# A change to a kernel

A Trainium2 kernel in raw Bass. Each change is traced through the code before it is run; then its result is given, and at the end why.

## The inputs

From the reference program:

~~~python
kernel_name = 'mk_seq_postln_d1_jaxref_r4_2d740a'
_drawn_inputs = setup_inputs
def setup_inputs(seed: int=0):
    np.random.seed(seed)
    _w = jnp.asarray
    def _L0_attn_setup():
        import jax, jax.numpy as jnp
        import numpy as np
        B, T, C = (2, 512, 512)
        NH, NKV, HD = (16, 8, 64)
        SOFTCAP = 50.0
        ROPE_BASE = 10000.0
        def _rotate_half(x):
            x1, x2 = (x[..., :x.shape[-1] // 2], x[..., x.shape[-1] // 2:])
            return jnp.concatenate((-x2, x1), axis=-1)
        def _rope_cos_sin(t, head_dim, dtype):
            inv_freq = 1.0 / ROPE_BASE ** (jnp.arange(0, head_dim, 2, dtype=jnp.int32).astype(jnp.float32) / head_dim)
            pos = jnp.arange(t, dtype=jnp.float32)
            freqs = pos[:, None] * inv_freq[None, :]
            emb = jnp.concatenate((freqs, freqs), axis=-1)
            return (jnp.cos(emb).astype(dtype)[None, None], jnp.sin(emb).astype(dtype)[None, None])
        key = jax.random.key(seed)
        ks = jax.random.split(key, 5)
        s = 0.02
        return {'X': jax.random.normal(ks[0], (B, T, C), dtype=jnp.float32), 'Wq': jax.random.normal(ks[1], (C, NH * HD), dtype=jnp.float32) * s, 'Wk': jax.random.normal(ks[2], (C, NKV * HD), dtype=jnp.float32) * s, 'Wv': jax.random.normal(ks[3], (C, NKV * HD), dtype=jnp.float32) * s, 'Wo': jax.random.normal(ks[4], (NH * HD, C), dtype=jnp.float32) * s}
    _L0_attn_in = _L0_attn_setup()
    def _L0_ffn_setup():
        import jax, jax.numpy as jnp
        import numpy as np
        EPS = 1e-07
        def per_token_quant_int8(x, eps=EPS):
            absmax = jnp.max(jnp.abs(x), axis=-1, keepdims=True)
            scale = jnp.maximum(absmax, eps) / 127.0
            q = jnp.clip(jnp.round(x / scale), -128, 127).astype(jnp.int8)
            return (q, scale)
        key = jax.random.key(seed)
        k1, k2, k3, k4 = jax.random.split(key, 4)
        B, S, IN, OUT = (4, 1024, 512, 512)
        x = jax.random.normal(k1, (B, S, IN), dtype=jnp.float32)
        weight = jax.random.randint(k2, (OUT, IN), -127, 128, dtype=jnp.int32).astype(jnp.int8)
        w_scale = jax.random.uniform(k3, (OUT, 1), dtype=jnp.float32) * 0.01 + 0.0001
        bias = jax.random.normal(k4, (OUT,), dtype=jnp.float32)
        return {'x': x, 'weight': weight, 'w_scale': w_scale, 'bias': bias}
    _L0_ffn_in = _L0_ffn_setup()
    _d = {'L0_attn_X': _L0_attn_in['X'], 'L0_attn_Wq': _L0_attn_in['Wq'], 'L0_attn_Wk': _L0_attn_in['Wk'], 'L0_attn_Wv': _L0_attn_in['Wv'], 'L0_attn_Wo': _L0_attn_in['Wo'], 'L0_ffn_weight': _L0_ffn_in['weight'], 'L0_ffn_w_scale': _L0_ffn_in['w_scale'], 'L0_ffn_bias': _L0_ffn_in['bias']}
    _x0 = _d['L0_attn_X']
    _d['L0_attn_X'] = jax.random.normal(jax.random.fold_in(jax.random.key(seed), 1), (4, 1024, 512), dtype=_x0.dtype)
    del _x0
    return _d
def setup_inputs(seed=0):
    import zlib
    import numpy as np
    out = dict(_drawn_inputs(seed))
    spreads = {}
    factors = {'L0_attn_Wq': 8.0, 'L0_attn_Wk': 8.0}
    for name, (base, spread) in spreads.items():
        noise = np.random.default_rng([zlib.crc32(name.encode()), seed]).standard_normal(out[name].shape)
        drawn = base * np.exp(spread * noise) if base else spread * noise
        out[name] = jnp.asarray(drawn.astype(out[name].dtype))
    for name, factor in factors.items():
        out[name] = (out[name] * factor).astype(out[name].dtype)
    return out
~~~

## The kernel

This version passes the check below.

~~~python
from contextlib import ExitStack
import numpy as np
import concourse.bass as bass
from concourse import mybir
ALU = mybir.AluOpType
ACT = mybir.ActivationFunctionType
F32 = mybir.dt.float32
F32R = mybir.dt.float32r
BF16 = mybir.dt.bfloat16
F16 = mybir.dt.float16
I8 = mybir.dt.int8
I32 = mybir.dt.int32
AX_X = mybir.AxisListType.X
P = 128
NH, NKV, HD = 16, 8, 64
SOFTCAP = 50.0
SCORE_SCALE = 256.0 ** -0.5
ROPE_BASE = 10000.0
QUANT_EPS, LN_EPS = 1e-7, 1e-5
ROUND = 12582912.0
def attention_block(
    nc: bass.Bass,
    X: bass.AP,
    X_T: bass.AP,
    Wq: bass.AP,
    Wk: bass.AP,
    Wv: bass.AP,
    Wo: bass.AP,
    ffn_weight_T: bass.AP,
    ffn_w_scale: bass.AP,
    ffn_bias: bass.AP,
    rope_cos: bass.AP,
    rope_sin: bass.AP,
    out: bass.AP,
):
    B, T, C = X.shape
    NT = T // P
    KC = C // P
    REP = NH // NKV
    KO = NH * HD // P
    QKV = (REP + 2) * HD
    NQK = REP + 1
    ONE, LOW, VW = HD, HD + 1, 2 * HD + 1
    G = 4
    GQ = T // G
    assert (T, C, REP, HD, KC) == (1024, 512, 2, 64, 4)
    def whole(c):
        return [[(c, kt)] for kt in range(2 * c + 1)]
    SCORE_BANKS = whole(0) + [[(0, 1), (1, 3)]] + whole(1) + whole(2) + [[(2, 5), (3, 7)]] + whole(3)
    NS = len(SCORE_BANKS) // 2
    def strips(s):
        found = []
        for i in range(2):
            for n, (c, kt) in enumerate(SCORE_BANKS[2 * s + i]):
                late = kt == 2 * c + 1
                found.append((c, kt, i * 512 + n * GQ, c * GQ + late * P, P if late else GQ))
        return found
    def diagonals(s):
        found = []
        for i in range(2):
            for n, (c, kt) in enumerate(SCORE_BANKS[2 * s + i]):
                if kt == 2 * c:
                    found.append((i * 512, 2, GQ))
                elif kt == 2 * c + 1 and n == 0:
                    found.append((i * 512, 4, P))
        return found
    LAST_TILE = [max(s for s in range(NS) if any(f[0] == c for f in strips(s))) for c in range(G)]
    MASKS = [len(diagonals(s)) for s in range(NS)]
    POOL_LOW = [s % 2 == 1 for s in range(NS)]
    PRING = 3
    XRING = 3
    XU = 4
    XW = T // XU
    FRING = 3
    wo_scratch = nc.dram_tensor("wo_split", [P, 2 * KO * C], F32, kind="Internal").ap()
    x_rows = X.rearrange("b (t p) c -> b t p c", p=P)
    x_cols = X_T.rearrange("b (k p) (u c) -> b u p k c", p=P, c=XW)
    out_rows = out.rearrange("b (t p) c -> b t p c", p=P)
    with ExitStack() as ctx:
        place = {}
        def sb(name, shape, dt=F32):
            place[name] = nc.sbuf_base
            return ctx.enter_context(nc.sbuf_tensor(name, shape, dt))
        def over(name, base, shape, dt, skip=0):
            return nc.alloc_sbuf_tensor_at(name, shape, dt, offset=place[base] + skip)
        def sem(name):
            return ctx.enter_context(nc.semaphore(name))
        w_split = sb("w_split", [P, 2, KC, NKV, QKV], F32R)
        xT = sb("xT", [P, 2, KC, T], F32R)
        x_raw = over("x_raw", "xT", [P, KC, T], F32, skip=4 * KC * T)
        y = sb("y", [P, NT, NH * HD])
        qkT = sb("qkT", [P, 2, 4, T], F32R)
        wo = over("wo", "qkT", [P, 2, KO, C], F32R)
        flat_y = y[:, :, :].rearrange("p a c -> p (a c)")
        raw_q, raw_k, raw_v = (flat_y[:, c0 * KC * HD:(c0 + n) * KC * HD].rearrange("p (k c) -> p k c", k=KC)
                               for c0, n in ((0, NH), (NH, NKV), (NH + NKV, NKV)))
        v = sb("v", [P, 2, NT, VW], F32R)
        y_his = over("y_his", "v", [P, 2, KO, P], F32R)
        y_lows = over("y_lows", "y", [P, NT, KO, P], F32R)
        probs = sb("probs", [P, PRING, T])
        prob_lo = over("prob_lo", "probs", [P, PRING, T], F32R)
        prob_hi = sb("prob_hi", [P, 2, T], F32R)
        sums = sb("sums", [P, 512])
        ffn_wT = sb("ffn_wT", [P, KC, C], BF16)
        cos = sb("cos", [P, NT, HD // 2])
        sin = sb("sin", [P, NT, HD // 2])
        ident = sb("ident", [P, P])
        ident16 = sb("ident16", [P, P], BF16)
        w_scale = sums[:, :]
        bias = sb("bias", [P, C])
        rot = sb("rot", [P, 2, NQK * HD])
        rot_sin = sb("rot_sin", [P, NQK * HD])
        x_in = sb("x_in", [P, XRING, C])
        z = over("z", "prob_hi", [P, 2, T], F32)[:, :, 0:C]
        q16 = over("q16", "prob_hi", [P, C], BF16, skip=4 * C)
        q16T = over("q16T", "prob_hi", [P, KC, P], BF16, skip=6 * C)
        f16 = over("f16", "prob_hi", [P, C], F16, skip=4 * (T + C))
        recip = sb("recip", [P, 2 * REP, 1])
        one = sb("one", [P, 1])
        stats = sb("stats", [P, 2, 6])
        mv = sb("mv", [P, 2, 2])
        veps = sb("veps", [P, 2])
        rstd = sb("rstd", [P, 2])
        shift = sb("shift", [P, 2])
        minus_half = sb("minus_half", [P, 1])
        eps = sb("eps", [P, 1])
        amax = sb("amax", [P, 2])
        in_scale = sb("in_scale", [P, 4])
        inv_scale = sb("inv_scale", [P, 1])
        blocks = probs[:, :, :].rearrange("p a (h c) -> p (a h) c", h=2)
        x1 = blocks[:, 0:2, :]
        ffn = blocks[:, 2:2 + FRING, :]
        q_big = blocks[:, 5, :]
        ps = ctx.enter_context(nc.psum_tensor("ps", [P, 8, 512], F32))
        S_BANK, PV_BANK, PROJ_BANK, TR_BANK = 0, 4, 6, 7
        scores = ps[:, 0:4, :].rearrange("p (a h) c -> p a (h c)", a=2)
        q16_ps = ps[:, PV_BANK, 0:C // 2].bitcast(BF16)
        ffn_ps = ps[:, PV_BANK + 1, :]
        w_loaded = [sem(f"w_loaded{k}") for k in range(KC)]
        w_hi_done = sem("w_hi_done")
        w_lo_done = sem("w_lo_done")
        wo_raw = sem("wo_raw")
        wo_hi_done = sem("wo_hi_done")
        wo_lo_done = sem("wo_lo_done")
        wo_stored = sem("wo_stored")
        wo_hi_loaded = sem("wo_hi_loaded")
        wo_lo_loaded = sem("wo_lo_loaded")
        ones_set = sem("ones_set")
        ffn_loaded = sem("ffn_loaded")
        ffn_cast = sem("ffn_cast")
        const_loaded = sem("const_loaded")
        bias_loaded = sem("bias_loaded")
        w_scale_loaded = sem("w_scale_loaded")
        const_zero = sem("const_zero")
        const_made = sem("const_made")
        xT_loaded = [sem(f"xT_loaded{u}") for u in range(XU)]
        x_loaded = [sem(f"x_loaded{s}") for s in range(XRING)]
        out_stored = [sem(f"out_stored{s}") for s in range(FRING)]
        xT_hi = sem("xT_hi")
        xT_lo = sem("xT_lo")
        projected = sem("projected")
        proj_read = sem("proj_read")
        rotated = sem("rotated")
        qk_turned = sem("qk_turned")
        qk_hi = sem("qk_hi")
        qk_ready = sem("qk_ready")
        scored = sem("scored")
        capped = sem("capped")
        exped = sem("exped")
        masked = sem("masked")
        pv_done = sem("pv_done")
        recip_done = sem("recip_done")
        rounded = sem("rounded")
        low_dve = sem("low_dve")
        low_pool = sem("low_pool")
        v_rounded = sem("v_rounded")
        sums_kept = sem("sums_kept")
        sums_turned = sem("sums_turned")
        group_out = sem("group_out")
        yT_turned = sem("yT_turned")
        yT_hi = sem("yT_hi")
        yT_lo = sem("yT_lo")
        o_done = sem("o_done")
        x1_done = sem("x1_done")
        stat1 = sem("stat1")
        mv1 = sem("mv1")
        veps1 = sem("veps1")
        rstd1 = sem("rstd1")
        shift1 = sem("shift1")
        z_done = sem("z_done")
        amax_done = sem("amax_done")
        floor_done = sem("floor_done")
        inv_done = sem("inv_done")
        q_big_done = sem("q_big_done")
        q_done = sem("q_done")
        q_turned = sem("q_turned")
        qT_ready = sem("qT_ready")
        acc_done = sem("acc_done")
        scaled = sem("scaled")
        biased = sem("biased")
        x2_done = sem("x2_done")
        stat2 = sem("stat2")
        mv2 = sem("mv2")
        veps2 = sem("veps2")
        rstd2 = sem("rstd2")
        shift2 = sem("shift2")
        normed = sem("normed")
        wait_passed = sem("wait_passed")
        def rows_upto(b, t):
            return b * NT + (t + 1)
        def x1_upto(b, t):
            return rows_upto(b, t) + 1
        def stores_upto(b, t):
            s = t % FRING
            return b * (16 * len(range(s, NT, FRING))) + 16 * (len(range(s, t + 1, FRING)) + 1)
        def scaled_before(b):
            return b * NT + 1
        def pairs_upto(b, j, t):
            return b * (NKV * NT) + (j * NT + t + 1)
        def splits_upto(b, j, t):
            return b * (NKV * NT // 2) + (j * NT + t + 1) // 2
        def scores_upto(b, g):
            return b * (NKV * NS) + (g + 1)
        def groups_upto(b, j, c):
            return b * (NKV * G) + (j * G + c + 1)
        def masks_upto(b, g):
            j, s = divmod(g, NS)
            return b * (NKV * sum(MASKS)) + (j * sum(MASKS) + sum(MASKS[:s + 1]))
        def lows_upto(b, g):
            j, s = divmod(g, NS)
            mine = [p == POOL_LOW[s] for p in POOL_LOW]
            return b * (NKV * sum(mine)) + (j * sum(mine) + sum(mine[:s + 1]))
        def group_ps(c):
            return ps[:, PV_BANK + c % 2, 0:2 * REP * LOW].rearrange("p (n e) -> p n e", e=LOW)
        def x_arrived(eng, b, t):
            s = t % XRING
            eng.wait_ge(x_loaded[s], b * (16 * len(range(s, NT, XRING))) + 16 * (t // XRING + 1))
        def parts_upto(b, u):
            return b * XU + (u + 1)
        def proj_bank(j, t):
            return t % 4 if j == 0 else 2 if (j, t) == (1, 0) else PROJ_BANK
        def turned_qk(j, t):
            bank = TR_BANK - (t // 2 % 2 if j == 0 else 0)
            return ps[:, bank, :].rearrange("p (i n c) -> p i n c", i=2, n=2)
        def ffn_tile(t):
            return ffn[:, -t % FRING, :]
        def y_hi(t):
            return y_his[:, t % 2, :, :]
        def y_lo(t):
            return y_lows[:, t, :, :]
        def proj_in(j, k):
            if k < NT - 1:
                return (j + 1, k + 1) if j + 1 < NKV else None
            return (j + 2, 0) if k == NS - 1 and j + 2 < NKV else None
        def turn_in(j, k):
            return (j + 1, k) if j + 1 < NKV and k in range(1, NT, 2) else None
        def pv_in(j, k):
            return (j, k - 2) if k >= 2 else (j - 1, NS - 2 + k) if j > 0 else None
        def group_in(j, k):
            if k == 2 and j > 0:
                return (j - 1, G - 1)
            return (j, LAST_TILE.index(k - 3)) if k - 3 in LAST_TILE[:G - 1] else None
        def split_in(j, k):
            return k - 2 if j == NKV - 1 and 0 <= k - 2 < XU else None
        def next_rows_steps(work, tail, b, after):
            for u in range(NT + 2):
                if b is not None:
                    work(b, u)
                for step, t in tail.get(u, []):
                    step(after, t)
        block = ctx.enter_context(nc.Block())
        @block.sync
        def _(sp):
            def load_x(b, t):
                sp.dma_start(x_in[:, t % XRING, :], x_rows[b, t]).then_inc(x_loaded[t % XRING], 16)
            def load_x_turned(b, u):
                sp.dma_start(x_raw[:, :, u * XW:(u + 1) * XW], x_cols[b, u]
                             ).then_inc(xT_loaded[u], 16)
            def loads(b, more):
                for t in range(XRING):
                    sp.wait_ge(x1_done, x1_upto(b - 1, NT - 1))
                    load_x(b, t)
                if more:
                    sp.wait_ge(projected, pairs_upto(b, NKV - 1, NT - 1))
                    for u in range(XU):
                        load_x_turned(b + 1, u)
                sp.wait_ge(wo_stored, 32)
                sp.wait_ge(scored, scores_upto(b, (NKV - 1) * NS - 1))
                sp.dma_start(wo[:, 0, :, :].rearrange("p k n -> p (k n)").bitcast(F32),
                             wo_scratch[:, 0:KO * C]).then_inc(wo_hi_loaded, 16)
                sp.wait_ge(scored, scores_upto(b, NKV * NS - 1))
                sp.dma_start(wo[:, 1, :, :].rearrange("p k n -> p (k n)").bitcast(F32),
                             wo_scratch[:, KO * C:2 * KO * C]).then_inc(wo_lo_loaded, 16)
                sp.wait_ge(sums_turned, groups_upto(b, NKV - 1, G - 1))
                sp.dma_start(w_scale, ffn_w_scale.rearrange("n a -> (a n)").partition_broadcast(P)
                             ).then_inc(w_scale_loaded, 16)
                for t in range(XRING, NT):
                    sp.wait_ge(x1_done, x1_upto(b, t - XRING))
                    load_x(b, t)
            sp.sem_inc(x1_done, 1)
            sp.sem_inc(scaled, 1)
            load_x_turned(0, 0)
            for k in range(KC):
                rows = slice(k * P, (k + 1) * P)
                for raw, src in ((raw_q, Wq), (raw_k, Wk), (raw_v, Wv)):
                    sp.dma_start(raw[:, k, :], src[rows, :]).then_inc(w_loaded[k], 16)
            for u in range(1, XU):
                load_x_turned(0, u)
            sp.dma_start(cos[:, :, :], rope_cos.rearrange("(t p) c -> p t c", p=P)).then_inc(const_loaded, 16)
            sp.dma_start(sin[:, :, :], rope_sin.rearrange("(t p) c -> p t c", p=P)).then_inc(const_loaded, 16)
            sp.dma_start(probs[:, 0, :].bitcast(I32)[:, 0:KC * C // 4].rearrange("p (k c) -> p k c", k=KC),
                         ffn_weight_T.rearrange("(k p) c -> p k c", p=P)).then_inc(ffn_loaded, 16)
            sp.dma_start(bias[:, :], ffn_bias.partition_broadcast(P)).then_inc(bias_loaded, 16)
            sp.wait_ge(w_hi_done, KC)
            sp.wait_ge(w_lo_done, KC)
            sp.dma_start(flat_y[:, 0:KO * C].rearrange("p (k n) -> p k n", k=KO),
                         Wo.rearrange("(k p) n -> p k n", p=P)).then_inc(wo_raw, 16)
            sp.wait_ge(wo_hi_done, 1)
            sp.dma_start(wo_scratch[:, 0:KO * C], flat_y[:, KO * C:2 * KO * C]).then_inc(wo_stored, 16)
            sp.wait_ge(wo_lo_done, 1)
            sp.dma_start(wo_scratch[:, KO * C:2 * KO * C], flat_y[:, 0:KO * C]).then_inc(wo_stored, 16)
            with sp.Fori(0, B - 1) as b:
                loads(b, True)
            loads(B - 1, False)
        @block.tensor
        def _(pe):
            def project(b, j, t):
                if j == 0:
                    pe.wait_ge(xT_lo, parts_upto(b, t * P // XW))
                    if t == 0:
                        if isinstance(b, int) and b == 0:
                            pe.wait_ge(w_lo_done, KC)
                        else:
                            pe.wait_ge(yT_lo, rows_upto(b - 1, NT - 1))
                    if t >= 4:
                        pe.wait_ge(proj_read, pairs_upto(b, 0, t - 4))
                elif (j, t) == (1, 0):
                    pe.wait_ge(proj_read, pairs_upto(b, 0, NT - 2))
                else:
                    pe.wait_ge(proj_read, pairs_upto(b, j, t - 1))
                rows = slice(t * P, (t + 1) * P)
                for k in range(KC):
                    for a, w in ((0, 0), (0, 1), (1, 0)):
                        mm = nc.tensor.matmul(ps[:, proj_bank(j, t), 0:QKV], xT[:, a, k, rows],
                                              w_split[:, w, k, j, :],
                                              start=(k == 0 and a == w == 0), stop=(k == KC - 1 and a == 1))
                mm.then_inc(projected, 1)
            def turn_qk(b, j, t):
                pe.wait_ge(rotated, pairs_upto(b, j, t))
                if (j, t) == (0, 1):
                    pe.wait_ge(x1_done, x1_upto(b - 1, NT - 1))
                elif j == 0 and t > 3:
                    pe.wait_ge(qk_ready, splits_upto(b, j, t - 4))
                elif j > 0:
                    pe.wait_ge(qk_ready, splits_upto(b, j, t - 2))
                turned = turned_qk(j, t)
                for i in range(2):
                    nc.tensor.transpose(turned[:, i, 0, :], rot[:, i, 0:REP * HD], ident[:, :])
                    mm = nc.tensor.transpose(turned[0:HD, i, 1, :], rot[:, i, REP * HD:NQK * HD], ident[:, :])
                mm.then_inc(qk_turned, 1)
            def score(b, j, s):
                g = j * NS + s
                if s == 0:
                    pe.wait_ge(qk_ready, splits_upto(b, j, NT - 1))
                if g == 1:
                    pe.wait_ge(proj_read, pairs_upto(b, 1, 0))
                if g >= 2:
                    pe.wait_ge(capped, scores_upto(b, g - 2))
                for c, kt, col, q0, n in strips(s):
                    keys = slice(kt * P, (kt + 1) * P)
                    for part in (0, 1):
                        mm = nc.tensor.matmul(
                            scores[:, g % 2, col:col + REP * n].rearrange("p (h q) -> p h q", h=REP),
                            qkT[:, j % 2, 2 + part, keys], qkT[:, j % 2, 0:REP, q0:q0 + n],
                            start=(part == 0), stop=(part == 1))
                mm.then_inc(scored, 1)
            def weigh(b, j, s):
                g = j * NS + s
                pe.wait_ge(low_pool if POOL_LOW[s] else low_dve, lows_upto(b, g))
                if s == 0:
                    pe.wait_ge(proj_read, pairs_upto(b, j, NT - 1))
                for c, kt, col, q0, n in strips(s):
                    first = (c, kt) == ((c, 0) if c % 2 == 0 else (c, 2 * c + 1))
                    if first and (j, c) == (0, 0):
                        pe.wait_ge(scaled, scaled_before(b))
                    if first and (j, c) >= (0, 2):
                        pe.wait_ge(group_out, groups_upto(b, j, c - 2))
                    for w0, w1, p in ((0, LOW, prob_hi), (0, LOW, prob_lo), (LOW, VW, prob_hi)):
                        sums_ps = ps[0:w1 - w0, PV_BANK + c % 2, :].rearrange("p (h q) -> p h q", h=REP)
                        ring = 2 if p is prob_hi else PRING
                        mm = nc.tensor.matmul(
                            sums_ps[:, :, GQ - n:GQ], v[:, j % 2, kt, w0:w1],
                            p[:, g % ring, col:col + REP * n].rearrange("p (h q) -> p h q", h=REP),
                            start=(first and w0 == 0 and p is prob_hi), stop=True, skip_group_check=True)
                mm.then_inc(pv_done, 1)
            def turn_sums(b, j, c):
                pe.wait_ge(sums_kept, groups_upto(b, j, c))
                for n in range(2 * REP):
                    mm = nc.tensor.transpose(group_ps(c)[:, n, :], sums[0:LOW, n * P:(n + 1) * P],
                                             ident[0:LOW, 0:LOW])
                mm.then_inc(sums_turned, 1)
            def turn_y(b, t):
                if t == 0:
                    pe.wait_ge(group_out, groups_upto(b, NKV - 1, G - 2))
                if t == (G - 1) * NT // G:
                    pe.wait_ge(group_out, groups_upto(b, NKV - 1, G - 1))
                if t < 2:
                    pe.wait_ge(capped, scores_upto(b, NKV * NS - 2 + t))
                if t >= 2:
                    pe.wait_ge(yT_lo, rows_upto(b, t - 2))
                for k in range(KO):
                    mm = nc.tensor.transpose(scores[:, t % 2, k * P:(k + 1) * P],
                                             y[:, t, k * P:(k + 1) * P], ident[:, :])
                mm.then_inc(yT_turned, 1)
            def project_out(b, t, half):
                bank = ps[:, PROJ_BANK + t % 2, :]
                products = [(k, a, w) for k in range(KO) for a, w in ((0, 0), (0, 1), (1, 0))]
                if t == 0:
                    products.sort(key=lambda p: p[2])
                    pe.wait_ge(wo_lo_loaded if half else wo_hi_loaded, b * 16 + 16)
                cut = (2 * KO if t == 0 else 3 * KO // 2)
                if half == 0:
                    pe.wait_ge(yT_lo, rows_upto(b, t))
                    if t >= 2:
                        pe.wait_ge(x1_done, x1_upto(b, t - 2))
                for n, (k, a, w) in list(enumerate(products))[cut if half else 0:None if half else cut]:
                    mm = nc.tensor.matmul(bank, (y_lo(t) if a else y_hi(t))[:, k, :], wo[:, w, k, :],
                                          start=(n == 0), stop=(n == 3 * KO - 1))
                if half:
                    mm.then_inc(o_done, 1)
            def turn_q(b, t):
                pe.wait_ge(q_done, rows_upto(b, t))
                for k in range(KC):
                    mm = nc.tensor.transpose(q16_ps[:, k * P:(k + 1) * P], q16[:, k * P:(k + 1) * P], ident16[:, :])
                mm.then_inc(q_turned, 1)
            def linear(b, t):
                pe.wait_ge(qT_ready, rows_upto(b, t))
                if t == 0:
                    pe.wait_ge(ffn_cast, 1)
                if t >= 1:
                    pe.wait_ge(scaled, 1 + rows_upto(b, t - 1))
                for k in range(KC):
                    mm = nc.tensor.matmul(ffn_ps, q16T[:, k, :], ffn_wT[:, k, :], start=(k == 0), stop=(k == KC - 1))
                mm.then_inc(acc_done, 1)
            def first_pair(b, u):
                if u >= 3 and u % 2 == 1:
                    turn_qk(b, 0, u - 2)
                if u < NT:
                    project(b, 0, u)
                if u == NT:
                    project(b, 1, 0)
            def attention(b):
                for j in range(NKV):
                    for k in range(NS):
                        score(b, j, k)
                        if k == 2 and (at := group_in(j, k)):
                            turn_sums(b, *at)
                        if at := proj_in(j, k):
                            project(b, *at)
                        if k != 2 and (at := group_in(j, k)):
                            turn_sums(b, *at)
                        if at := turn_in(j, k):
                            turn_qk(b, *at)
                        if at := pv_in(j, k):
                            weigh(b, *at)
                turn_y(b, 0)
                weigh(b, NKV - 1, NS - 2)
                project_out(b, 0, 0)
                weigh(b, NKV - 1, NS - 1)
                turn_y(b, 1)
                turn_sums(b, NKV - 1, G - 1)
                project_out(b, 0, 1)
            def row_phase(b):
                for t in range(1, NT):
                    if t + 1 < NT:
                        turn_y(b, t + 1)
                    if t >= 2:
                        turn_q(b, t - 2)
                    project_out(b, t, 0)
                    if t >= 2:
                        linear(b, t - 2)
                    project_out(b, t, 1)
            tail = {0: [(turn_q, NT - 2)], 2: [(linear, NT - 2)], 3: [(turn_q, NT - 1)], 4: [(linear, NT - 1)]}
            pe.wait_ge(const_made, 3)
            next_rows_steps(first_pair, {}, 0, None)
            with pe.Fori(0, B - 1) as b:
                attention(b)
                row_phase(b)
                next_rows_steps(first_pair, tail, b + 1, b)
            attention(B - 1)
            row_phase(B - 1)
            next_rows_steps(first_pair, tail, None, B - 1)
        @block.scalar
        def _(act):
            for k in range(KC):
                act.wait_ge(w_loaded[k], 48)
                for raw, c0, c1 in ((raw_q, 0, REP * HD), (raw_k, REP * HD, NQK * HD), (raw_v, NQK * HD, QKV)):
                    cp = nc.scalar.activation(w_split[:, 0, k, :, c0:c1],
                                              raw[:, k, :].rearrange("p (j c) -> p j c", j=NKV), ACT.Copy)
                cp.then_inc(w_hi_done, 1)
            def prepare_wo(*_):
                act.wait_ge(ffn_cast, 1)
                act.wait_ge(wo_raw, 16)
                act.wait_ge(w_lo_done, KC)
                nc.scalar.activation(flat_y[:, KO * C:2 * KO * C].bitcast(F32R), flat_y[:, 0:KO * C],
                                     ACT.Copy).then_inc(wo_hi_done, 1)
            def split_x(b, u):
                act.wait_ge(xT_loaded[u], b * 16 + 16)
                cols = slice(u * XW, (u + 1) * XW)
                nc.scalar.activation(xT[:, 0, :, cols], x_raw[:, :, cols], ACT.Copy).then_inc(xT_hi, 1)
            def round_qk(b, j, t):
                act.wait_ge(qk_turned, splits_upto(b, j, t))
                rows = slice((t - 1) * P, (t + 1) * P)
                for n, dst, src, part in ((0, 0, 0, 0), (1, 0, HD, 0), (2, 0, 0, 1), (2, HD, 0, 1)):
                    cp = nc.scalar.activation(
                        qkT[dst:dst + HD, j % 2, n, rows].rearrange("p (i c) -> p i c", i=2),
                        turned_qk(j, t)[src:src + HD, :, part, :], ACT.Copy)
                cp.then_inc(qk_hi, 1)
            def cap(b, g):
                act.wait_ge(scored, scores_upto(b, g))
                for s in {0: (), 1: (0, 2), 2: (1,)}.get(g, ()):
                    act.wait_ge(out_stored[s], stores_upto(b, s - FRING))
                if g >= PRING:
                    act.wait_ge(pv_done, scores_upto(b, g - PRING))
                nc.scalar.activation(probs[:, g % PRING, :], scores[:, g % 2, :], ACT.Tanh,
                                     scale=SCORE_SCALE / SOFTCAP).then_inc(capped, 1)
            def exponent(b, g):
                act.wait_ge(capped, scores_upto(b, g))
                nc.scalar.activation(probs[:, g % PRING, :], probs[:, g % PRING, :], ACT.Exp,
                                     scale=SOFTCAP).then_inc(exped, 1)
            def keep_sums(b, j, c):
                act.wait_ge(pv_done, scores_upto(b, j * NS + LAST_TILE[c]))
                if (j, c) == (0, 0):
                    act.wait_ge(scaled, scaled_before(b))
                else:
                    act.wait_ge(sums_turned, groups_upto(b, j, c - 1))
                nc.scalar.activation(sums[0:LOW, :], ps[0:LOW, PV_BANK + c % 2, :], ACT.Copy).then_inc(sums_kept, 1)
            def split_y(b, t):
                act.wait_ge(yT_turned, rows_upto(b, t))
                nc.scalar.activation(y_hi(t),
                                     scores[:, t % 2, :].rearrange("p (k n) -> p k n", k=KO),
                                     ACT.Copy).then_inc(yT_hi, 1)
            def norm1(b, t):
                act.wait_ge(shift1, rows_upto(b, t))
                if t >= 2:
                    act.wait_ge(x2_done, rows_upto(b, t - 2))
                nc.scalar.activation(z[:, t % 2, :], x1[:, t % 2, :], ACT.Identity, bias=shift[:, 0:1],
                                     scale=rstd[:, 0:1]).then_inc(z_done, 1)
            def norm2(b, t):
                act.wait_ge(shift2, rows_upto(b, t))
                nc.scalar.activation(ffn_tile(t), ffn_tile(t), ACT.Identity,
                                     bias=shift[:, 1:2], scale=rstd[:, 1:2]).then_inc(normed, 1)
            def store(b, t):
                act.wait_ge(normed, rows_upto(b, t))
                act.dma_start(out_rows[b, t], ffn_tile(t)).then_inc(out_stored[t % FRING], 16)
            def keep_q(b, t):
                act.wait_ge(q_turned, rows_upto(b, t))
                nc.scalar.activation(q16T[:, :, :].rearrange("p k n -> p (k n)"), q16_ps, ACT.Copy).then_inc(qT_ready, 1)
            def first_pair(b, u):
                if u >= 3 and u % 2 == 1:
                    round_qk(b, 0, u - 2)
            def attention(b, more):
                for j in range(NKV):
                    for k in range(NS):
                        g = j * NS + k
                        if at := group_in(j, k):
                            keep_sums(b, *at)
                        if k == NT - 1 and (at := turn_in(j, k)):
                            round_qk(b, *at)
                        cap(b, g)
                        if more and (u := split_in(j, k)) is not None:
                            split_x(b + 1, u)
                        exponent(b, g)
                        if k != NT - 1 and (at := turn_in(j, k)):
                            round_qk(b, *at)
                split_y(b, 0)
                keep_sums(b, NKV - 1, G - 1)
                split_y(b, 1)
            def row_phase(b):
                for t in range(1, NT):
                    if t + 1 < NT:
                        split_y(b, t + 1)
                    if t >= 4:
                        store(b, t - 4)
                    if t >= 2:
                        keep_q(b, t - 2)
                    if t >= 1:
                        norm1(b, t - 1)
                    if t >= 3:
                        norm2(b, t - 3)
            tail = {0: [(store, NT - 4), (keep_q, NT - 2)], 1: [(norm1, NT - 1), (norm2, NT - 3)],
                    2: [(store, NT - 3)], 3: [(keep_q, NT - 1)], 6: [(norm2, NT - 2)],
                    7: [(store, NT - 2)], NT + 1: [(norm2, NT - 1), (store, NT - 1)]}
            for s in range(FRING):
                act.sem_inc(out_stored[s], 16)
            for u in range(XU):
                split_x(0, u)
            next_rows_steps(first_pair, {6: [(prepare_wo, None)]}, 0, None)
            with act.Fori(0, B - 1) as b:
                attention(b, True)
                row_phase(b)
                next_rows_steps(first_pair, tail, b + 1, b)
            attention(B - 1, False)
            row_phase(B - 1)
            next_rows_steps(first_pair, tail, None, B - 1)
            for s in range(FRING):
                act.wait_ge(out_stored[s], stores_upto(B, s - FRING))
        @block.vector
        def _(dve):
            for k in range(KC):
                dve.wait_ge(w_hi_done, k + 1)
                for raw, c0, c1 in ((raw_q, 0, REP * HD), (raw_k, REP * HD, NQK * HD), (raw_v, NQK * HD, QKV)):
                    sub = nc.vector.tensor_tensor(
                        w_split[:, 1, k, :, c0:c1], raw[:, k, :].rearrange("p (j c) -> p j c", j=NKV),
                        w_split[:, 0, k, :, c0:c1].bitcast(F32), ALU.subtract)
                sub.then_inc(w_lo_done, 1)
            def split_x(b, u):
                dve.wait_ge(xT_hi, parts_upto(b, u))
                cols = slice(u * XW, (u + 1) * XW)
                nc.vector.tensor_tensor(xT[:, 1, :, cols], x_raw[:, :, cols],
                                        xT[:, 0, :, cols].bitcast(F32), ALU.subtract).then_inc(xT_lo, 1)
            def set_ones(b):
                if isinstance(b, int) and b == 0:
                    dve.wait_ge(const_made, 3)
                else:
                    dve.wait_ge(o_done, rows_upto(b - 1, NT - 1))
                nc.vector.tensor_copy(v[:, :, :, ONE:LOW], one[:, :].unsqueeze(1).unsqueeze(1).broadcast_to([P, 2, NT, 1])
                                      ).then_inc(ones_set, 1)
            def rope(b, j, t):
                n = j * NT + t
                dve.wait_ge(projected, pairs_upto(b, j, t))
                bank = ps[:, proj_bank(j, t), :]
                whole = bank[:, 0:NQK * HD]
                halves = whole.rearrange("p (h s d) -> p h s d", h=NQK, s=2)
                swapped = bass.AP(tensor=whole.tensor, offset=whole.offset + HD // 2,
                                  ap=[[8 * 512, P], [HD, NQK], [-(HD // 2), 2], [1, HD // 2]])
                cos_t = cos[:, t, :].unsqueeze(1).unsqueeze(1).broadcast_to([P, NQK, 2, HD // 2])
                sin_t = sin[:, t, :].unsqueeze(1).unsqueeze(1).broadcast_to([P, NQK, 2, HD // 2])
                turned = rot[:, t % 2, :].rearrange("p (h s d) -> p h s d", h=NQK, s=2)
                if (j, t) != (0, 0):
                    dve.wait_ge(rotated, pairs_upto(b, j, t - 1))
                sines = rot_sin[:, :].rearrange("p (h s d) -> p h s d", h=NQK, s=2)
                nc.vector.tensor_copy(v[:, j % 2, t, 0:HD], bank[:, NQK * HD:QKV]).then_inc(v_rounded, 1)
                nc.vector.tensor_tensor(sines, swapped, sin_t, ALU.mult)
                dve.wait_ge(v_rounded, pairs_upto(b, j, t))
                nc.vector.tensor_tensor(v[:, j % 2, t, LOW:VW], bank[:, NQK * HD:QKV],
                                        v[:, j % 2, t, 0:HD].bitcast(F32), ALU.subtract)
                if n >= 2:
                    dve.wait_ge(qk_turned, splits_upto(b, 0, n - 2 + (t + 1) % 2))
                nc.vector.tensor_tensor(turned, halves, cos_t, ALU.mult).then_inc(proj_read, 1)
                dve.wait_ge(proj_read, pairs_upto(b, j, t))
                nc.vector.tensor_tensor(turned[:, :, 0, :], turned[:, :, 0, :], sines[:, :, 0, :], ALU.subtract)
                nc.vector.tensor_tensor(turned[:, :, 1, :], turned[:, :, 1, :], sines[:, :, 1, :],
                                        ALU.add).then_inc(rotated, 1)
            def split_qk(b, j, t):
                dve.wait_ge(qk_hi, splits_upto(b, j, t))
                rows = slice((t - 1) * P, (t + 1) * P)
                for n, hi, dst, src, part in ((0, 0, HD, 0, 0), (1, 1, HD, HD, 0), (3, 2, 0, 0, 1), (3, 2, HD, 0, 1)):
                    sub = nc.vector.tensor_tensor(
                        qkT[dst:dst + HD, j % 2, n, rows].rearrange("p (i c) -> p i c", i=2),
                        turned_qk(j, t)[src:src + HD, :, part, :],
                        qkT[0:HD, j % 2, hi, rows].rearrange("p (i c) -> p i c", i=2).bitcast(F32), ALU.subtract)
                sub.then_inc(qk_ready, 1)
            def round_probs(b, g):
                if MASKS[g % NS]:
                    dve.wait_ge(masked, masks_upto(b, g))
                else:
                    dve.wait_ge(exped, scores_upto(b, g))
                if g >= 2:
                    dve.wait_ge(pv_done, scores_upto(b, g - 2))
                nc.vector.tensor_copy(prob_hi[:, g % 2, :], probs[:, g % PRING, :]).then_inc(rounded, 1)
            def low_probs(b, g):
                dve.wait_ge(rounded, scores_upto(b, g))
                nc.vector.tensor_tensor(prob_lo[:, g % PRING, :], probs[:, g % PRING, :],
                                        prob_hi[:, g % 2, :].bitcast(F32), ALU.subtract).then_inc(low_dve, 1)
            def finish_group(b, j, c):
                dve.wait_ge(sums_turned, groups_upto(b, j, c))
                if (j, c) == (0, 0):
                    dve.wait_ge(wo_stored, 32)
                else:
                    dve.wait_ge(group_out, groups_upto(b, j, c - 1))
                nc.vector.reciprocal(recip[:, :, :], group_ps(c)[:, :, ONE:LOW]).then_inc(recip_done, 1)
                dve.wait_ge(recip_done, groups_upto(b, j, c))
                rows = y[:, 2 * c:2 * c + 2, j * REP * HD:(j + 1) * REP * HD].rearrange("p t (h d) -> p h t d", h=REP)
                nc.vector.tensor_tensor(
                    rows, group_ps(c)[:, :, 0:ONE].rearrange("p (h t) d -> p h t d", h=REP),
                    recip[:, :, :].rearrange("p (h t) a -> p h t a", h=REP).broadcast_to([P, REP, 2, HD]),
                    ALU.mult).then_inc(group_out, 1)
            def split_y(b, t):
                dve.wait_ge(yT_hi, rows_upto(b, t))
                nc.vector.tensor_tensor(y_lo(t), scores[:, t % 2, :].rearrange("p (k n) -> p k n", k=KO),
                                        y_hi(t).bitcast(F32), ALU.subtract).then_inc(yT_lo, 1)
            def shift2_by(b, t):
                shift_by(b, t, 1, rstd2, shift2)
            def residual1(b, t):
                dve.wait_ge(o_done, rows_upto(b, t))
                x_arrived(dve, b, t)
                if t >= 2:
                    dve.wait_ge(z_done, rows_upto(b, t - 2))
                nc.vector.tensor_tensor(x1[:, t % 2, :], ps[:, PROJ_BANK + t % 2, :], x_in[:, t % XRING, :],
                                        ALU.add).then_inc(x1_done, 1)
                dve.wait_ge(x1_done, x1_upto(b, t))
                if t >= 1:
                    dve.wait_ge(shift1, rows_upto(b, t - 1))
                nc.vector.bn_stats(stats[:, 0, :], x1[:, t % 2, :]).then_inc(stat1, 1)
                dve.wait_ge(stat1, rows_upto(b, t))
                dve.sem_inc(wait_passed, 1)
                nc.vector.bn_aggr(mv[:, 0, :], stats[:, 0, :]).then_inc(mv1, 1)
            def shift_by(b, t, n, rstd_done, done):
                dve.wait_ge(rstd_done, rows_upto(b, t))
                nc.vector.tensor_scalar(shift[:, n:n + 1], mv[:, n, 0:1], rstd[:, n:n + 1], -1.0, ALU.mult,
                                        ALU.mult).then_inc(done, 1)
            def quantise(b, t):
                dve.wait_ge(z_done, rows_upto(b, t))
                if t >= 1:
                    dve.wait_ge(q_done, rows_upto(b, t - 1))
                if t >= 4:
                    dve.wait_ge(scaled, 1 + rows_upto(b, t - 4))
                nc.vector.tensor_reduce(amax[:, 0:1], z[:, t % 2, :], AX_X, ALU.max,
                                        apply_absolute_value=True).then_inc(amax_done, 1)
                dve.wait_ge(amax_done, rows_upto(b, t))
                nc.vector.tensor_scalar(in_scale[:, t % 4:t % 4 + 1], amax[:, 0:1], QUANT_EPS, 1.0 / 127.0,
                                        ALU.max, ALU.mult).then_inc(floor_done, 1)
                dve.wait_ge(floor_done, rows_upto(b, t))
                nc.vector.reciprocal(inv_scale[:, :], in_scale[:, t % 4:t % 4 + 1]).then_inc(inv_done, 1)
                dve.wait_ge(inv_done, rows_upto(b, t))
                nc.vector.tensor_scalar(q_big, z[:, t % 2, :], inv_scale[:, 0:1], ROUND, ALU.mult,
                                        ALU.add).then_inc(q_big_done, 1)
                dve.wait_ge(q_big_done, rows_upto(b, t))
                if t >= 1:
                    dve.wait_ge(q_turned, rows_upto(b, t - 1))
                nc.vector.tensor_scalar(q16[:, :], q_big, ROUND, None, ALU.subtract).then_inc(q_done, 1)
            def rescale(b, t):
                dve.wait_ge(acc_done, rows_upto(b, t))
                if t == 0:
                    dve.wait_ge(w_scale_loaded, b * 16 + 16)
                if t >= FRING:
                    dve.wait_ge(out_stored[t % FRING], stores_upto(b, t - FRING))
                nc.vector.scalar_tensor_tensor(out=ffn_tile(t), in0=ffn_ps,
                                               scalar=in_scale[:, t % 4:t % 4 + 1], in1=w_scale,
                                               op0=ALU.mult, op1=ALU.mult).then_inc(scaled, 1)
            def stats2(b, t):
                dve.wait_ge(x2_done, rows_upto(b, t))
                if t >= 1:
                    dve.wait_ge(shift2, rows_upto(b, t - 1))
                nc.vector.bn_stats(stats[:, 1, :], ffn_tile(t)).then_inc(stat2, 1)
                dve.wait_ge(stat2, rows_upto(b, t))
                dve.sem_inc(wait_passed, 1)
                nc.vector.bn_aggr(mv[:, 1, :], stats[:, 1, :]).then_inc(mv2, 1)
            def first_pair(b, u):
                if u == 0:
                    set_ones(b)
                if u < NT:
                    rope(b, 0, u)
                if u >= 3 and u % 2 == 1:
                    split_qk(b, 0, u - 2)
            def attention(b, more):
                def probs_of(g):
                    round_probs(b, g)
                    if not POOL_LOW[g % NS]:
                        low_probs(b, g)
                rope(b, 1, 0)
                for j in range(NKV):
                    for k in range(NS):
                        if (j, k) != (0, 0):
                            probs_of(j * NS + k - 1)
                        if at := group_in(j, k):
                            finish_group(b, *at)
                        if k != NT and (at := turn_in(j, k - (k < NT - 1))):
                            split_qk(b, *at)
                        if at := proj_in(j, k):
                            rope(b, *at)
                        if more and (u := split_in(j, k)) is not None:
                            split_x(b + 1, u)
                split_y(b, 0)
                probs_of(NKV * NS - 1)
                finish_group(b, NKV - 1, G - 1)
                split_y(b, 1)
            def row_phase(b):
                residual1(b, 0)
                for t in range(1, NT):
                    shift_by(b, t - 1, 0, rstd1, shift1)
                    if t + 1 < NT:
                        split_y(b, t + 1)
                    quantise(b, t - 1)
                    if t >= 3:
                        stats2(b, t - 3)
                    if t >= 2:
                        rescale(b, t - 2)
                    if t >= 3:
                        shift2_by(b, t - 3)
                    residual1(b, t)
            def shift_last(b, t):
                shift_by(b, t, 0, rstd1, shift1)
            tail = {0: [(stats2, NT - 3), (shift_last, NT - 1)], 1: [(shift2_by, NT - 3), (quantise, NT - 1)],
                    2: [(rescale, NT - 2)], 4: [(rescale, NT - 1)], 5: [(stats2, NT - 2)], 6: [(shift2_by, NT - 2)],
                    NT: [(stats2, NT - 1)], NT + 1: [(shift2_by, NT - 1)]}
            for u in range(XU):
                split_x(0, u)
            dve.wait_ge(const_loaded, 32)
            next_rows_steps(first_pair, {}, 0, None)
            with dve.Fori(0, B - 1) as b:
                attention(b, True)
                row_phase(b)
                next_rows_steps(first_pair, tail, b + 1, b)
            attention(B - 1, False)
            row_phase(B - 1)
            next_rows_steps(first_pair, tail, None, B - 1)
        @block.gpsimd
        def _(pool):
            nc.gpsimd.memset(minus_half[:, :], -0.5).then_inc(const_zero, 1)
            nc.gpsimd.memset(eps[:, :], LN_EPS).then_inc(const_zero, 1)
            nc.gpsimd.memset(ident[:, :], 0.0).then_inc(const_zero, 1)
            nc.gpsimd.memset(ident16[:, :], 0.0).then_inc(const_zero, 1)
            nc.gpsimd.memset(one[:, :], 1.0).then_inc(const_made, 1)
            pool.wait_ge(const_zero, 4)
            for i in (ident, ident16):
                nc.gpsimd.affine_select(out=i[:, :], in_=i[:, :], compare_op=ALU.not_equal, fill=1.0, base=0,
                                        pattern=[[-1, P]], channel_multiplier=1).then_inc(const_made, 1)
            def mask(b, g):
                if not MASKS[g % NS]:
                    return
                pool.wait_ge(exped, scores_upto(b, g))
                pool.sem_inc(wait_passed, 1)
                for col, n, step in diagonals(g % NS):
                    view = probs[:, g % PRING, col:col + P]
                    diag = bass.AP(tensor=view.tensor, offset=view.offset,
                                   ap=[[PRING * T, P], [step, n], [1, P]])
                    nc.gpsimd.affine_select(out=diag, in_=diag, compare_op=ALU.is_ge, fill=0.0, base=0,
                                            pattern=[[0, n], [1, P]], channel_multiplier=-1
                                            ).then_inc(masked, 1)
            def low_probs(b, g):
                if POOL_LOW[g % NS]:
                    pool.wait_ge(rounded, scores_upto(b, g))
                    nc.gpsimd.tensor_tensor(prob_lo[:, g % PRING, :], probs[:, g % PRING, :],
                                            prob_hi[:, g % 2, :].bitcast(F32), ALU.subtract).then_inc(low_pool, 1)
            def inverse_std(b, t, n, mv_done, eps_done, done, used):
                pool.wait_ge(mv_done, rows_upto(b, t))
                if t >= 1:
                    pool.wait_ge(used, rows_upto(b, t - 1))
                nc.gpsimd.tensor_tensor(veps[:, n:n + 1], mv[:, n, 1:2], eps[:, :], ALU.add).then_inc(eps_done, 1)
                pool.wait_ge(eps_done, rows_upto(b, t))
                nc.gpsimd.tensor_tensor(rstd[:, n:n + 1], veps[:, n:n + 1], minus_half[:, :],
                                        ALU.pow).then_inc(done, 1)
            def residual2(b, t):
                pool.wait_ge(scaled, 1 + rows_upto(b, t))
                if t >= 1:
                    pool.wait_ge(x2_done, rows_upto(b, t - 1))
                nc.gpsimd.tensor_tensor(f16[:, :], ffn_tile(t), bias[:, :], ALU.add).then_inc(biased, 1)
                pool.wait_ge(biased, rows_upto(b, t))
                nc.gpsimd.tensor_tensor(ffn_tile(t), f16[:, :], z[:, t % 2, :], ALU.add).then_inc(x2_done, 1)
            pool.wait_ge(ffn_loaded, 16)
            nc.gpsimd.tensor_copy(ffn_wT[:, :, :].rearrange("p k c -> p (k c)"),
                                  probs[:, 0, :].bitcast(I8)[:, 0:KC * C]).then_inc(ffn_cast, 1)
            pool.wait_ge(wo_hi_done, 1)
            nc.gpsimd.tensor_tensor(flat_y[:, 0:KO * C].bitcast(F32R), flat_y[:, 0:KO * C],
                                    flat_y[:, KO * C:2 * KO * C], ALU.subtract).then_inc(wo_lo_done, 1)
            pool.wait_ge(bias_loaded, 16)
            with pool.Fori(0, B) as b:
                for g in range(NKV * NS):
                    if g >= 1:
                        low_probs(b, g - 1)
                    mask(b, g)
                low_probs(b, NKV * NS - 1)
                for t in range(NT + 3):
                    if 0 <= t - 1 < NT:
                        inverse_std(b, t - 1, 0, mv1, veps1, rstd1, z_done)
                    if 0 <= t - 3 < NT:
                        inverse_std(b, t - 3, 1, mv2, veps2, rstd2, normed)
                    if 0 <= t - 2 < NT:
                        residual2(b, t - 2)
_INS = ["L0_attn_X", "L0_attn_Wq", "L0_attn_Wk", "L0_attn_Wv", "L0_attn_Wo", "L0_ffn_weight",
        "L0_ffn_w_scale", "L0_ffn_bias"]
def rope_tables(T):
    inv_freq = (1.0 / np.float32(ROPE_BASE) ** (np.arange(0, HD, 2, dtype=np.float32) / np.float32(HD))
                ).astype(np.float32)
    angle = (np.arange(T, dtype=np.float32)[:, None] * inv_freq[None, :]).astype(np.float32)
    sine = np.sin(angle).astype(np.float32)
    return np.cos(angle).astype(np.float32), sine
def kernel(**inputs):
    import concourse.bacc as bacc
    from concourse.bass_utils import run_bass_kernel_spmd
    nc = bacc.Bacc("TRN2", target_bir_lowering=False, num_devices=1)
    arrays = {name: np.ascontiguousarray(inputs[name]) for name in _INS}
    arrays["L0_ffn_weight"] = np.ascontiguousarray(arrays["L0_ffn_weight"].T).view(np.int32)
    X = arrays.pop("L0_attn_X")
    arrays = {"X": X, "X_T": np.ascontiguousarray(X.transpose(0, 2, 1)), **arrays}
    B, T, C = X.shape
    arrays["rope_cos"], arrays["rope_sin"] = rope_tables(T)
    args = [nc.dram_tensor(name, a.shape, mybir.dt.from_np(a.dtype), kind="ExternalInput").ap()
            for name, a in arrays.items()]
    result = nc.dram_tensor("result", (B, T, C), F32, kind="ExternalOutput").ap()
    attention_block(nc, *args, result)
    r = run_bass_kernel_spmd(nc, [arrays], core_ids=[0])
    return r.results[0]["result"]
~~~

## The check

Each version is built for the chip and then run in the instruction-level simulator with its race detector on. The run must end, and the outputs must be finite and agree with the reference within bounds. A version can fail by a data race, a semaphore race, a deadlock, NaN or inf, wrong values, a read of memory that it has not written, or a refusal by the build. The simulator fills memory that was never written with NaN and refuses most reads of bytes that still belong to an earlier tile.

## Change 1, to the kernel above

~~~diff
--- before.py
+++ after.py
@@ -556,7 +556,13 @@
             def keep_q(b, t):
                 act.wait_ge(q_turned, rows_upto(b, t))
                 nc.scalar.activation(q16T[:, :, :].rearrange("p k n -> p (k n)"), q16_ps, ACT.Copy).then_inc(qT_ready, 1)
+            def round_v(b, t):
+                act.wait_ge(projected, pairs_upto(b, 0, t))
+                nc.scalar.activation(v[:, 0, t, 0:HD], ps[:, proj_bank(0, t), NQK * HD:QKV],
+                                     ACT.Copy).then_inc(v_rounded, 1)
             def first_pair(b, u):
+                if u < NT:
+                    round_v(b, u)
                 if u >= 3 and u % 2 == 1:
                     round_qk(b, 0, u - 2)
             def attention(b, more):
@@ -640,7 +646,8 @@
                 if (j, t) != (0, 0):
                     dve.wait_ge(rotated, pairs_upto(b, j, t - 1))
                 sines = rot_sin[:, :].rearrange("p (h s d) -> p h s d", h=NQK, s=2)
-                nc.vector.tensor_copy(v[:, j % 2, t, 0:HD], bank[:, NQK * HD:QKV]).then_inc(v_rounded, 1)
+                if j > 0:
+                    nc.vector.tensor_copy(v[:, j % 2, t, 0:HD], bank[:, NQK * HD:QKV]).then_inc(v_rounded, 1)
                 nc.vector.tensor_tensor(sines, swapped, sin_t, ALU.mult)
                 dve.wait_ge(v_rounded, pairs_upto(b, j, t))
                 nc.vector.tensor_tensor(v[:, j % 2, t, LOW:VW], bank[:, NQK * HD:QKV],
~~~

### Trace

1. Hunks in order.
 - ACT gains `round_v(b, t)`. It waits on `projected`, reads PSUM `ps[:, proj_bank(0, t), 192:256]`, writes `v[:, 0, t, 0:64]` and increments `v_rounded`. `first_pair` calls it for u = 0..7, before `round_qk`.
 - DVE's `rope` makes its V copy, with its increment, only for j > 0. The later wait on `v_rounded` stays.

2. Operand legality and values. ScalarE may read fp32 PSUM and write SBUF. The output is the F32R tile `v`, and `ACT.Copy` into F32R already serves `w_split` and `xT`. Columns are NQK*HD = 192 to QKV = 256, the same 64 as before. The low part is still taken from `v[...].bitcast(F32)`, so the high and low parts still sum to V.

3. Does the `v_rounded` count hold? Per batch there are 8 ACT increments and 56 DVE increments, 64 in all, matching `pairs_upto`. For b=0, t=0 the wait is 1, and at t=7 it is 8. DVE passes 8 only after all eight ACT increments, then `rope(0,1,0)` adds the ninth and waits for 9. At the end of the batch `rope(0,7,7)` waits for 64.

4. Can ACT's increment 65 slip before DVE's 64th? `round_v(1,0)` needs `projected` at 65. PE issues that project after `weigh(0,7,0)`, which waits `proj_read` of (7,7), and DVE increments that after its wait for 64. So the two incrementers take ordered turns. ACT may run ahead within j = 0, but one in-order queue does it and the waits are monotone. No semaphore race shows.

5. Does ACT overwrite live bytes of `v`? `y_his` lies over `v`: 8192 of 8256 bytes. Its readers are DVE `split_y` and PE `project_out`. DVE's read precedes `yT_lo`, which PE's `project(b+1,0,0)` waits for at the last row. PE's own reads precede that project in its queue; the Trainium skill's TensorE page states that matmuls start and complete in program order. So `projected` covers both. `set_ones` is not ordered with `round_v`, but it writes only column 64 while ACT writes 0..63. Later readers in `weigh` reach ACT's write through `v_rounded`, then `proj_read`. The SBUF side closes.

6. Is a PSUM bank rewritten under ACT's read? `project(b,0,4)` writes bank 0 after `proj_read` for t=0. DVE's `proj_read` increment comes after `dve.wait_ge(v_rounded, ...)`, so ACT's read is finished. For t=7, bank 3 is next written by score g=1, which waits `proj_read` of (1,0). Closed for PE writes.

7. Can the new queue order deadlock at the batch turn?
 - u=0: PE projects (0,0), then `turn_q(6)`. ACT does `round_v(0)`, then `keep_q(6)`. DVE's rope needs only the former.
 - u=1: `round_v(1)` precedes `norm1(7)`, whose `shift1` DVE makes in its u=0 tail.
 - u=2: `rope(2)` waits for the first `qk_turned`. PE issues that `turn_qk` at u=3 before `project(3)`, needing `rotated` of t=1 only.
 - u=3: `round_v(3)` waits for `project(3)`, which follows that turn; `round_qk(1)` then feeds `split_qk(1)`.
 - u=6 and 7: the b=0 `prepare_wo` depends on SP and Pool alone; the other tail's `norm2(6)` depends on DVE's u=6 shift, after a rope already served. u=7 closes likewise.
 No cycle appears.

8. Do two engines touch one PSUM bank at once? After `projected` reaches 1, ACT reads bank 0, columns 192:256, on 128 partitions. DVE passes the same `projected` wait and issues `tensor_tensor(sines, swapped, sin_t, ALU.mult)`, reading bank 0, columns 0:192. The only order from ACT to DVE is the wait on `v_rounded`, which stands after the sines instruction. Nothing orders DVE's sines before ACT either.

9. Before the change the V copy and the sines read were on one engine, so this pair did not exist. The Trainium skill's PSUM page says ScalarE-read with VectorE-read on one bank and quadrant raises `PSUM_COLLISION`, even at disjoint columns, and can return wrong data. The pair recurs for every t: t=3 in bank 3, t=7 in bank 3, and again in each batch. The first open pair is at b=0, t=0.

10. Elsewhere in the code, ACT and DVE reads of one bank are separated: `split_qk` waits `qk_hi`, DVE's `split_y` waits `yT_hi`, and `finish_group` waits `sums_turned`. The new pair has no such line.

11. Weighing: counts, SBUF reuse and liveness close. The unordered ACT and DVE reads of one projection bank remain and hold on every schedule as a missing order. The doubt is whether the race detector counts two reads as a bank conflict; if not, the version would pass. The forecast is a PSUM bank conflict.

Verdict before the run: it fails with a data race (chance of passing: 40 in 100).

### Result

The version failed with a data race.

~~~text
PsumBankConflict: PSUM bank conflict (core 0): Activation READ(ps) and the earlier DVE READ(ps) both use PSUM bank 0, partitions 0-31, and nothing orders them: the earlier instruction is DVE instruction #18 and engine Activation is only synchronized with DVE instructions through #13.
Prior Instruction I-7621 : DVE TensorTensor wait:S[projected]>=1 out=[dt.float32@rot_sin_set:[[192, 128], [1, 192]]] in=[dt.float32@ps_set+32:[[4096, 128], [64, 3], [-32, 2], [1, 32]], dt.float32@sin_set:[[256, 128], [0, 3], [0, 2], [1, 32]]] op=AluOpType.mult 
Current Instruction I-5834 : ACT Activation wait:S[projected]>=1 out=[dt.float32r@v_set:[[2064, 128], [1, 64]]] in=[dt.float32@ps_set+192:[[4096, 128], [1, 64]], 0, 1, 0] func=ActivationFunctionType.Copy  update:S[v_rounded]++1
~~~

## Trying a fix

Steps 8 and 9 found it. Activation I-5834 reads `ps_set+192` in bank 0 after `projected>=1`; DVE I-7621, the sines multiply, reads `ps_set+32` of that bank after the same wait. Its queue reaches `v_rounded` only afterwards. That wait must precede the multiply.

~~~diff
--- before.py
+++ after.py
@@ -649,6 +649,6 @@
                 if j > 0:
                     nc.vector.tensor_copy(v[:, j % 2, t, 0:HD], bank[:, NQK * HD:QKV]).then_inc(v_rounded, 1)
+                dve.wait_ge(v_rounded, pairs_upto(b, j, t))
                 nc.vector.tensor_tensor(sines, swapped, sin_t, ALU.mult)
-                dve.wait_ge(v_rounded, pairs_upto(b, j, t))
                 nc.vector.tensor_tensor(v[:, j % 2, t, LOW:VW], bank[:, NQK * HD:QKV],
                                         v[:, j % 2, t, 0:HD].bitcast(F32), ALU.subtract)
~~~

Every DVE read of a projection bank in `rope` now follows the ACT copy for j = 0, and the copy follows older DVE reads through `proj_read` and `projected`. Counts are unchanged, and the copy needs nothing from the same `rope`, so no cycle arises. For j > 0 DVE waits on its own earlier copy. The remaining risk is a hidden fault between `set_ones` and ACT's writes into `v`, whose columns are disjoint, or at the batch turn. Chance of passing: 90 in 100.

The patched version passed the check.

The pass confirms that the pair in `rope` is ordered and that no fault hid behind it in the simulator; the patched version was not run on a chip. The patch is a cure and keeps ACT's V copy. For j > 0 the sines read now also waits for DVE's own copy, more order than needed. "through `proj_read` and `projected`" is false for t < 4: `project` waits there on no `proj_read`, and the later batches' order comes from `yT_lo`.

## Why change 1 failed

The deciding rule stands in the message and on the Trainium skill's PSUM page alike: two engines may not touch one bank × quadrant at once, reads included, so disjoint columns do not help. Before the change one strict-FIFO engine, DVE, made both reads. A chip would be harmed when the two reads overlap: the page measured that pairing raising `PSUM_COLLISION`, mostly with wrong data.

The trace in hindsight. The forecast was right. Steps 8 and 9 decided it.

Step 7 is false in "`prepare_wo` depends on SP and Pool alone": it also has `act.wait_ge(w_lo_done, KC)`, and DVE makes those four increments. DVE makes them at its start, before `split_x`, so the absence of a cycle still holds. Step 7 is also incomplete in "needing `rotated` of t=1 only": at `(j, t) == (0, 1)` `turn_qk` also has `pe.wait_ge(x1_done, x1_upto(b - 1, NT - 1))`. SP's `sp.sem_inc(x1_done, 1)` serves it at b=0. Later it is served by DVE's `residual1` of the batch before, which precedes the `rope` calls of batch b, so this adds no cycle either.

The failing result settles step 11's doubt: the detector counts two reads as a bank conflict. It did not test the closures on semaphore counts, `v` reuse and deadlock. The patched version keeps ACT's copy and ran to the end with no fault reported, which agrees with them.

To carry over. When a PSUM read moves from VectorE to ScalarE, list every read or write of that bank and quadrant left on the old engine and check that a wait orders each against the moved one, even for disjoint columns. A wait placed after the first remaining read does not cover that read.
